# A change to a kernel

A Trainium2 kernel in raw Bass. Each change is traced through the code before it is run; then its result is given, and at the end why.

## The inputs

From the reference program:

~~~python
kernel_name = 'mk_xattn_ffn_d1_seqx_r8_4f8848'
~~~

The reference program's inputs, by name, type and shape:

~~~text
x: float32 [4, 256, 256]
ctx_1024: float32 [4, 256, 128]
L0_xattn_in_proj_w: float32 [256, 128]
L0_xattn_conv_w: float32 [256, 4]
L0_xattn_conv_b: float32 [256]
L0_xattn_x_proj_w: float32 [40, 256]
L0_xattn_dt_proj_w: float32 [256, 8]
L0_xattn_dt_proj_b: float32 [256]
L0_xattn_A_log: float32 [256, 16]
L0_xattn_D: float32 [256]
L0_ffn_sw1: float32 [2, 256, 176]
L0_ffn_sb1: float32 [2, 176]
L0_ffn_sw2: float32 [2, 176, 256]
L0_ffn_sb2: float32 [2, 256]
L0_ffn_rw1: float32 [32, 256, 176]
L0_ffn_rb1: float32 [32, 176]
L0_ffn_rw2: float32 [32, 176, 256]
L0_ffn_rb2: float32 [32, 256]
L0_ffn_router_w: float32 [256, 32]
L0_ffn_router_b: float32 [32]
~~~

## The kernel

This version passes the check below. Parts that the changes do not touch are left out, as marked.

~~~python
from contextlib import ExitStack
import concourse.bass as bass
from concourse import mybir
F32 = mybir.dt.float32
F32R = mybir.dt.float32r
BF16 = mybir.dt.bfloat16
ALU = mybir.AluOpType
ACT = mybir.ActivationFunctionType
AX = mybir.AxisListType
P = 128
B, L, DX = 4, 256, 256
DC_IN = 128
KD = DX // P
NS, DR, KC = 16, 8, 4
NR, NSH, HID, TOPK = 32, 2, 176, 6
NT_S = -(-NSH * HID // P)
NT_R = NR * HID // P
NT = NT_S + NT_R
PAIRS = [[0, 1], [2]] + [[t, t + 1] for t in range(NT_S, NT, 2)]
NP = len(PAIRS)
NPR = NT_R // 2
NC = NS // 2
GROW = 16
GEXP = P // GROW
NG = NR // GEXP
NPART = HID // GROW
NBC = 2 * NS
NXA = NBC + DR
EPS = 1e-5
LOWEST = -3.0e38
HUGE = 3.0e38
WCH = 4
NW = -(-NT // WCH)
WRING = 4
BRING = 4
PAR = {}
# ... lines 37 to 41 left out
NPAR = _at
NPAR_EARLY = PAR["cb"][1]
ZB = 4
SKEW = 3
RING = 6
B2_AT = 4
SINGLE0 = NP - NPR
BURING = 4
UNITS = [(("bu", _c, _k), max(2 * _c + _k - 1, 0)) for _c in range(NC) for _k in range(KD)]
for _c in range(NC):
    for _k in range(KD):
        _u = 2 * _c + _k
        UNITS += [(("decay", _c, _k), max(_u - 1, 0)), (("scan", _c, _k), _u),
                  (("prod", _c, _k), _u), (("fold", _c, _k), _u)]
ZGATE = [("stats", 2), ("rs1", 3), ("nb1", 4), ("zz", 5), ("ez1", 6), ("ez2", 7), ("ez3", 8), ("zmul", 10)]
BACK = [("yfold", 16), ("x1", 17), ("x1s", 18), ("mean", 19), ("centre", 19), ("sq", 19), ("sqs", 19), ("var", 20), ("r2", 20), ("norm", 20), ("logits", 21),
        ("xh", 21), ("xl", 21), ("top", 21), ("ex", 22), ("gates", 22), ("turn", 23)]
THIS = UNITS + ZGATE + BACK
NEXT = [("xin", 14), ("cv0", 15), (("taps", 1, KC), 16), ("econv", 17), ("uclip", 17), ("usig", 18), ("u", 19), ("xall", 20),
        ("dtl", 21), ("dt", 21), ("sp", 22), ("over", 22), ("delta", 23)]
BEHIND = ("var", "logits", "xall", "dt", "turn")
HEAD = [(("warm", None, 11), 0), ("xin", 0), (("warm", None, 16), 0), ("cv0", 0), (("taps", 1, KC), 0), (("warm", "conv_done", 6), 0), ("econv", 0), ("uclip", 0),
        (("warm", "uclip_done", 8), 0), ("usig", 0), ("w1h", 0), ("w1l", 0), (("warm", "usig_done", 4), 0), ("u", 0), ("stats", 0), ("xall", 0),
        ("dtl", 0), ("w1h", 0), ("w1l", 0), ("dt", 0), ("sp", 0), ("over", 0), ("rs1", 0), ("w1h", 0), ("delta", 0), ("nb1", 0)]
HEAD += [(("bu", 0, _k), 0) for _k in range(KD)]
for _c in range(NC):
    HEAD += [(("decay", _c, _k), 0) for _k in range(KD)]
    HEAD += [(("bu", _c + 1, _k), 0) for _k in range(KD)] if _c + 1 < NC else []
    HEAD += [("w1l", 0)] if _c in (1, 3, 5, 6, 7) else []
    HEAD += [(n, 0) for n in ((), (), ("zz",), ("ez1",), ("ez2",), ("ez3",), ("zmul",), ())[_c]]
    HEAD += [("w1h", 0)] if _c in (1, 2, 4, 5) else []
    HEAD += [("xin", 1), ("cv0", 1)] if _c == NC - 1 else []
    for _k in range(KD):
        HEAD += [(("scan", _c, _k), 0), (("prod", _c, _k), 0)]
    HEAD += [(("sum", _c - 1), 0)] if _c else []
HEAD += [("w1h", 0), ("w1l", 0), (("warm", None, 12), 0), (("sum", NC - 1), 0), ("w1h", 0), ("w1l", 0), ("w1h", 0), ("w1l", 0),
         (("taps", 1, 2), 1), (("warm", None, 22), 0), ("w1h", 0), ("x1", 0), ("mean", 0), (("warm", None, 13), 0), (("taps", 2, 3), 1),
         ("centre", 0), ("sq", 0), ("w1l", 0), (("taps", 3, KC), 1), ("var", 0), ("econv", 1), ("uclip", 1), ("r2", 0),
         (("warm", None, 31), 0), ("norm", 0), ("usig", 1), ("xh", 0), ("logits", 0), ("w1h", 0), ("w1l", 0), ("u", 1), ("xl", 0),
         ("top", 0), ("ex", 0), ("xall", 1), ("gates", 0), ("dtl", 1)]
OPEN = [[("dt", 1), ("sp", 1), ("over", 1), ("delta", 1)],
        [("spread", 0), ("turn", 0)],
        [("acc_free", 0)] +
        [(n, 1) for n in (("bu", 0, 0), ("decay", 0, 0), ("bu", 0, 1), ("decay", 0, 1), ("bu", 1, 0), ("scan", 0, 0), ("prod", 0, 0),
                          ("decay", 1, 0), ("bu", 1, 1), ("scan", 0, 1), ("prod", 0, 1), ("decay", 1, 1), ("scan", 1, 0),
                          ("prod", 1, 0), ("fold", 1, 0), "stats")]]
SPLIT = []
BIG = 2.0 ** 63
def xattn_ffn_kernel(nc: bass.Bass, xT_d, xr_d, ctx_d, par_d, small_d, w1_d, w2_d, bc_d, gates_d, out_d):
    ctx = ExitStack()
    with ctx:
        def sb(name, shape, dt=F32):
            return ctx.enter_context(nc.sbuf_tensor(name, shape, dt))
        def ps(name, shape, dt=F32):
            return ctx.enter_context(nc.psum_tensor(name, shape, dt))
        def sem(name):
            return ctx.enter_context(nc.semaphore(name))
# ... lines 99 to 102 left out
        w1h = sb("w1h", [P, NT, KD * P], F32R)
        w1l = sb("w1l", [P, NT, KD * P], F32R)
        w2 = sb("w2", [P, RING, 2, DX])
        with nc.sbuf_tensor("bt", [P, BRING, 2, L], F32) as bt, nc.sbuf_tensor("ct", [P, BRING, 2, L], F32) as ct:
# ... lines 107 to 111 left out
        def pv(name):
            return par[:, PAR[name][0]:PAR[name][1]]
        win, cb, dtb, dd, rb, b1, ident = (pv(n) for n in ("win", "cb", "dtb", "dd", "rb", "b1", "ident"))
# ... lines 115 to 126 left out
        rs1 = sb("rs1", [P, KD])
        nb1 = sb("nb1", [P, KD])
        cv = sb("cv", [P, KD, L])
        e1 = sb("e1", [P, KD, L])
        u = sb("u", [P, KD, L])
        xd = sb("xd", [NXA, L])
        delta = sb("delta", [P, KD, L])
        du = sb("du", [P, KD, L])
# ... lines 135 to 139 left out
        dtl = xd[NBC:NXA, :]
        sp, ez = e1, cv
        y = pr[:, :, 0:L]
        xs, sq = ya[:, :, L:2 * L], y
        wide = ya[:, :, 0:L]
        x1s, sqs = ya[:, 0, 0:L], ya[:, 1, 0:L]
        r2, n1, n2 = pr[:, 0, L:2 * L], pr[:, 1, L:2 * L], pr[:, 0, 0:L]
        xh = sb("xh", [P, 2, KD, L], F32R)
        xl = sb("xl", [P, 2, KD, L], F32R)
# ... lines 149 to 164 left out
        acc = ps("acc", [P, KD, L])
        dA = [ps(f"dA{k}", [P, 2, L]) for k in range(KD)]
        xdt, xc = dA
# ... lines 168 to 171 left out
        ld_w1 = [sem(f"ld_w1_{i}") for i in range(WRING)]
        ld_b = [sem(f"ld_b_{i}") for i in range(BRING)]
        ld_c = [sem(f"ld_c_{i}") for i in range(BRING)]
        ld_w2 = [sem(f"ld_w2_{i}") for i in range(RING)]
        ld_g = [sem(f"ld_g_{i}") for i in range(2)]
        w1h_done, w1l_done = sem("w1h_done"), sem("w1l_done")
        dve_front_step, dve_z_step, dve_back_step, dve_router_step = (sem(n) for n in ("dve_front_step", "dve_z_step",
                                                                                        "dve_back_step",
                                                                                        "dve_router_step"))
        act_front_step, act_z_step = sem("act_front_step"), sem("act_z_step")
        aexp_done, aneg_done, const_done = sem("aexp_done"), sem("aneg_done"), sem("const_done")
        names = ["xin_done", "conv_done", "econv_done", "u_done", "xall_done", "dtl_done", "bc_spilled", "dt_done", "abs_done", "wide_done", "half_done", "half_added", "spread_done",
                 "v_done", "sp_done", "delta_done", "zz_done", "ez_done", "zmul_done", "bu_done", "da_ready",
                 "scan_done", "prod_done", "y_folded", "x1_done", "x1_halved", "sq_halved", "xs_done", "mean_done", "sq_done", "xc_done", "var_done", "r2_done",
                 "xh_done", "xl_done", "logits_done", "nm_done", "ex_done", "g34_done", "turned", "gates_done",
                 "z_ready", "relu_done", "hg_done", "ot_done", "stored", "spilled", "lnvar_done", "aggr_done", "rs1_done", "nb1_done",
                 "cv0_done", "y_added", "uclip_done", "usig_done", "hh_done", "hl_done", "w2h_done", "w2l_done",
                 "l2_done", "ones_done"]
        S = {n: sem(n) for n in names}
        block = ctx.enter_context(nc.Block())
        def wait_w2(eng, b, p):
            eng.wait_ge(ld_w2[p % RING], b * (16 * NP // RING) + 16 * (p // RING + 1))
        def wait_bc(eng, ld, b, c):
            eng.wait_ge(ld[c % BRING], b * (16 * NC // BRING) + 16 * (c // BRING + 1))
        def flat(t):
            return t[:, :, :].rearrange("p a b -> p (a b)")
        class Steps:
            def __init__(self, eng, s, per):
                self.eng, self.s, self.n, self.per, self.base = eng, s, per, per, 0
            def start(self, b):
                assert self.n == self.per, self.n
                self.n, self.base = 0, b * self.per
            def did(self, ins):
                ins.then_inc(self.s, 1)
                self.n += 1
            def wait(self):
                self.eng.wait_ge(self.s, self.base + self.n)
            def then(self, ins):
                self.did(ins)
                self.wait()
        def run(eng, pair, step):
            def beside(b, p, this=True, later=True):
                return ([(n, b + 1) for n, at in THIS if this and at == p] +
                        [(n, b + 2) for n, at in NEXT if later and at == p])
# ... lines 216 to 230 left out
        def before(b, p, d):
            return (b, p - d) if p >= d else (b - 1, p - d + NP)
        def exists(b, p, d):
            return not (type(b) is int and b == 0 and p < d)
        def split(b, p):
            return p in SPLIT or (type(b) is int and b == B - 1)
        def nth_split(b, p):
            return b * len(SPLIT) + sum(split(b, q) for q in range(p + 1))
        def final_batch(b):
            return type(b) is int and b == B - 1
        def total(b, k):
            return dA[0][:, 0, :] if k and final_batch(b) else acc[:, k, :]
        def first(b):
            return type(b) is int and b == 0
        def xin(b):
            return z[ZB - 1] if type(b) is int and b == 1 else misc
        def newton(b):
            return (z[1][:, 0, :], z[2][:, 0, :]) if first(b) else (n1, n2)
        def products(b, c):
            return (pr, ya)[c % 2] if first(b) else (pr if c else ya)
        @block.sync
        def _(eng):
            eng.dma_start(par[:, 0:NPAR_EARLY], par_d[:, 0:NPAR_EARLY]).then_inc(ld_early, 16)
            eng.dma_start(ctxT[:, 0], ctx_d[:, 0]).then_inc(ld_early, 16)
            eng.dma_start(xr[:, 0], xr_d[:, 0]).then_inc(ld_xr, 16)
            eng.dma_start(par[:, NPAR_EARLY:], par_d[:, NPAR_EARLY:]).then_inc(ld_par, 16)
# ... lines 257 to 259 left out
            def load_w1(i):
                a, e = i * WCH, min(NT, (i + 1) * WCH)
                if i >= WRING:
                    eng.wait_ge(w1l_done, i - WRING + 1)
                eng.dma_start(stage[:, i % WRING, 0:(e - a) * KD * P].rearrange("p (t m) -> p t m", m=KD * P),
                              w1_d[:, a:e, :]).then_inc(ld_w1[i % WRING], 16)
            def spill_bc(b):
                eng.wait_ge(S["dtl_done"], b + 1)
                eng.dma_start(bc_d[b % 2], xd[0:NBC, :]).then_inc(S["bc_spilled"], 16)
            def load_bc(b, c):
                if b * NC + c >= BRING:
                    eng.wait_ge(S["prod_done"], (b * NC + c - BRING + 1) * KD)
                else:
                    eng.wait_ge(S["bc_spilled"], 16)
                if c == 0:
                    eng.wait_ge(S["bc_spilled"], 16 * b + 16)
                for row, dst, ld in ((2 * c, bt, ld_b), (NS + 2 * c, ct, ld_c)):
                    eng.dma_start(dst[:, c % BRING], bc_d[b % 2, row:row + 2, :].rearrange(
                        "(o n) l -> o n l", o=1).broadcast_to([P, 2, L])).then_inc(ld[c % BRING], 16)
            def load_w2(p):
                t, n = PAIRS[p][0], len(PAIRS[p])
                eng.dma_start(w2[:, p % RING, 0:n, :], w2_d[:, t:t + n, :]).then_inc(ld_w2[p % RING], 16)
            def load_xr(b):
                eng.dma_start(xr[:, b % 2], xr_d[:, b]).then_inc(ld_xr, 16)
            def store(b):
                eng.wait_ge(S["ot_done"], b + 2)
                eng.dma_start(out_d[:, :, b, :], x1[:, b % 2]).then_inc(S["stored"], 16)
            def next_w2(b, p):
                eng.wait_ge(S["l2_done"], b * NP + p + 1)
                load_w2((p + RING) % NP)
            def load_gates(b, half):
                for g in (2 * half, 2 * half + 1):
                    eng.dma_start(gt[:, g, :], gates_d[b % 2, g * GEXP:(g + 1) * GEXP, :].rearrange(
                        "(e o) l -> e o l", o=1).broadcast_to([GEXP, GROW, L])).then_inc(ld_g[half], 16)
            for i in range(3):
                load_w1(i)
            eng.dma_start(ctxT[:, 1], ctx_d[:, 1]).then_inc(ld_ctx, 16)
            spill_bc(0)
            load_bc(0, 0)
            load_bc(0, 1)
            load_w1(3)
            load_bc(0, 2)
            load_bc(0, 3)
            load_w1(4)
            load_w1(5)
            load_bc(0, 4)
            load_bc(0, 5)
            load_w1(6)
            load_bc(0, 6)
            load_w1(7)
            load_bc(0, 7)
            for p in range(RING):
                load_w2(p)
# ... lines 313 to 318 left out
            for b in range(B):
# ... lines 320 to 327 left out
                for p in range(NP):
# ... lines 329 to 346 left out
                    if p == 6 and b == 0:
                        eng.wait_ge(S["xin_done"], 2)
                        for f in range(2, B):
                            eng.dma_start(ctxT[:, f % 2], ctx_d[:, f]).then_inc(ld_ctx, 16)
# ... lines 351 to 353 left out
                    elif b:
                        next_w2(b - 1, p - SKEW + NP)
            eng.wait_ge(S["half_added"], 1)
            eng.dma_start(out_d[:, 0, B - 1, :], x1[:, (B - 1) % 2, 0, :]).then_inc(S["stored"], 16)
            eng.wait_ge(S["ot_done"], B + 1)
# ... lines 359 to 361 left out
        def _(pe):
            def sum_states(c):
                for k in range(KD):
                    for j in range(2):
                        if j == 0:
                            pe.wait_ge(S["prod_done"], c * KD + k + 1)
                        mm = pe.matmul(acc[:, k, :], ident, (pr, ya)[c % 2][:, k, j * L:(j + 1) * L],
                                       start=c + k + j == 0, stop=c == NC - 1 and j == 1, skip_group_check=True)
                mm.then_inc(S["y_added"], 1)
            def step(name, b):
                if name[0] == "sum":
# ... lines 373 to 379 left out
                elif name == "xin":
# ... lines 381 to 387 left out
                    for k in range(KD):
                        mm = pe.matmul(xin(b)[:, k, :], win[:, k * P:(k + 1) * P], ctxT[:, b % 2, :], start=True, stop=True)
                    mm.then_inc(S["xin_done"], 1)
                elif name == "xall":
                    if first(b):
                        pe.wait_ge(ld_par, 32)
                    else:
                        pe.wait_ge(S["prod_done"], b * NC * KD)
                    pe.wait_ge(S["u_done"], b + 1)
                    for k in range(KD):
                        mm = pe.matmul(xdt[0:NXA, 0, :], xall[:, k, :], u[:, k, :], start=k == 0, stop=k == KD - 1)
                    mm.then_inc(S["xall_done"], 1)
                elif name == "dt":
                    pe.wait_ge(S["dtl_done"], b + 1)
                    for k in range(KD):
                        mm = pe.matmul(xdt[:, k, :], dtw[:, k * P:(k + 1) * P], dtl, start=True, stop=True)
                    mm.then_inc(S["dt_done"], 1)
                elif name == "mean":
                    if first(b):
                        pe.wait_ge(const_done, 3)
                    if first(b):
                        pe.wait_ge(S["x1_done"], 1)
                        for k in range(KD):
                            mm = pe.matmul(misc[:, 0, :], meanw[:], x1[:, 0, k, :], start=k == 0, stop=k == KD - 1)
                    else:
                        pe.wait_ge(S["x1_halved"], b)
                        mm = pe.matmul(misc[:, 0, :], meanw[:], x1s, start=True, stop=True)
                    mm.then_inc(S["mean_done"], 1)
                elif name == "var":
                    if first(b):
                        pe.wait_ge(S["sq_done"], 1)
                        for k in range(KD):
                            mm = pe.matmul(misc[:, 0, :], meanw[:], sq[:, k, :], start=k == 0, stop=k == KD - 1)
                    else:
                        pe.wait_ge(S["sq_halved"], b)
                        mm = pe.matmul(misc[:, 0, :], meanw[:], sqs, start=True, stop=True)
                    mm.then_inc(S["var_done"], 1)
                elif name == "spread":
                    pe.wait_ge(S["wide_done"], 1)
                    for g in range(2):
                        for t in range(2):
                            mm = pe.matmul(acc[:, g, t * P:(t + 1) * P], wide[:, t, g * P:(g + 1) * P], ident,
                                           start=True, stop=True)
                    mm.then_inc(S["spread_done"], 1)
                elif name == "acc_free":
                    pe.wait_ge(ld_g[0], 32)
                elif name == "turn":
                    pe.wait_ge(S["g34_done"], b + 1)
                    for t in range(2):
                        mm = pe.matmul(misc[0:NR + NSH, 1, t * P:(t + 1) * P], g34[:, t, :], ident, start=True, stop=True)
                    mm.then_inc(S["turned"], 1)
                elif name == "logits":
                    pe.wait_ge(S["xs_done"], b + 1)
                    for t in range(2):
                        for k in range(KD):
                            mm = pe.matmul(misc[:, t, 0:NR], xs[:, k, t * P:(t + 1) * P], rw[:, k, :],
                                           start=k == 0, stop=k == KD - 1)
                    mm.then_inc(S["logits_done"], 1)
            def second_layer(b, p):
                if split(b, p):
# ... lines 448 to 457 left out
                for i, k in order:
# ... lines 459 to 465 left out
                        for n, (weights, h) in enumerate(parts):
# ... lines 467 to 469 left out
                            if last and final_batch(b) and k == 0:
                                mm.then_inc(S["half_done"], 1)
                mm.then_inc(S["l2_done"], 1)
                if p == B2_AT:
                    for k in range(KD):
                        pe.matmul(total(b, k), b2x[:, k * P:(k + 1) * P], gT[:], start=False, stop=False,
                                  skip_group_check=True)
            def pair(b, p, beside):
# ... lines 478 to 481 left out
                for i, t in enumerate(PAIRS[p]):
                    if t % WCH == 0:
                        pe.wait_ge(w1l_done, t // WCH + 1)
                    for k in range(KD):
# ... lines 486 to 489 left out
                        mm = pe.matmul(z[p % ZB][:, i, :], w1h[:, t, one], xh_, start=False, stop=k == KD - 1)
                mm.then_inc(S["z_ready"], 1)
                for name, at in beside:
                    if name not in BEHIND:
# ... lines 494 to 503 left out
        def _(act):
# ... lines 505 to 507 left out
            def split_w1(n):
                for i in todo[:n]:
                    a, e = i * WCH, min(NT, (i + 1) * WCH)
                    act.wait_ge(ld_w1[i % WRING], 16 * (i // WRING + 1))
                    act.activation(w1h[:, a:e, :].rearrange("p t m -> p (t m)"), stage[:, i % WRING, 0:(e - a) * KD * P],
                                   ACT.Copy).then_inc(w1h_done, 1)
                del todo[:n]
            def step(name, b):
                if name == "cv0":
                    fr.start(b)
                    if first(b):
                        act.wait_ge(ld_early, 32)
                    else:
                        act.wait_ge(S["zmul_done" if type(b) is int and b == 1 else "ez_done"], b)
                    act.wait_ge(S["xin_done"], b + 1)
                    for k in range(KD):
                        ins = act.activation(cv[:, k, :], xin(b)[:, k, :], ACT.Identity, scale=cw[:, k, KC - 1:KC],
                                             bias=cb[:, k:k + 1])
                    ins.then_inc(S["cv0_done"], 1)
                elif name == "econv":
                    act.wait_ge(S["conv_done"], b + 1)
                    act.activation(e1[:], cv[:], ACT.Exp, scale=-1.0).then_inc(S["econv_done"], 1)
                elif name == "usig":
                    if first(b):
                        act.wait_ge(ld_par, 32)
                        act.activation(aneg[:], pv("alog"), ACT.Exp).then_inc(aexp_done, 1)
                    act.wait_ge(S["uclip_done"], b + 1)
                    fr.then(act.activation(e1[:], e1[:], ACT.Ln))
                    act.activation(e1[:], e1[:], ACT.Exp, scale=-1.0).then_inc(S["usig_done"], 1)
                elif name == "dtl":
                    act.wait_ge(S["xall_done"], b + 1)
                    if not first(b):
                        act.wait_ge(S["bc_spilled"], 16 * b)
                        act.wait_ge(S["dt_done"], b)
                    act.activation(xd[:], xdt[0:NXA, 0, :], ACT.Copy).then_inc(S["dtl_done"], 1)
                elif name == "sp":
                    act.wait_ge(S["dt_done"], b + 1)
                    for k in range(KD):
                        ins = act.activation(sp[:, k, :], xdt[:, k, :], ACT.Abs, bias=dtb[:, k:k + 1])
                    ins.then_inc(S["abs_done"], 1)
                    act.wait_ge(S["abs_done"], b + 1)
                    fr.then(act.activation(sp[:], sp[:], ACT.Exp, scale=-1.0))
                    act.activation(sp[:], sp[:], ACT.Ln, bias=1.0).then_inc(S["sp_done"], 1)
                elif name[0] == "decay":
                    c, k = name[1:]
                    if c:
                        act.wait_ge(S["prod_done"], (b * NC + c - 1) * KD + k + 1)
                    else:
                        act.wait_ge(S["delta_done"], b + 1)
                        if first(b):
                            act.wait_ge(aneg_done, 1)
                            act.wait_ge(const_done, 3)
                    act.activation(dA[k][:, :, 0:1], zeros, ACT.Copy)
                    for j in range(2):
                        n = k * NS + 2 * c + j
                        ins = act.activation(dA[k][:, j, 1:L], delta[:, k, 1:L], ACT.Exp,
                                             scale=aneg[:, n:n + 1])
                    ins.then_inc(S["da_ready"], 1)
                elif name == "w1h":
                    split_w1(1)
                elif name == "rs1":
                    zs.start(b)
                    act.wait_ge(S["aggr_done"], b + 1)
                    zs.then(act.activation(rs1[:], mv[:, :, 1], ACT.Ln, bias=epsc[:]))
                    act.activation(rs1[:], rs1[:], ACT.Exp, scale=-0.5).then_inc(S["rs1_done"], 1)
                elif name == "zz":
                    act.wait_ge(S["nb1_done"], b + 1)
                    for k in range(KD):
                        ins = act.activation(sz[:, k, :], xr[:, b % 2, k, :], ACT.Identity, scale=rs1[:, k:k + 1],
                                             bias=nb1[:, k:k + 1])
                    ins.then_inc(S["zz_done"], 1)
                elif name == "ez1":
                    act.wait_ge(S["zz_done"], b + 1)
                    act.wait_ge(S["u_done"], b + 1)
                    zs.did(act.activation(ez[:], sz[:], ACT.Exp, scale=-1.0))
                elif name == "ez2":
                    zs.wait()
                    zs.did(act.activation(ez[:], ez[:], ACT.Ln, bias=1.0))
                elif name == "ez3":
                    zs.wait()
                    act.activation(ez[:] if first(b) else misc[:], ez[:], ACT.Exp, scale=-1.0).then_inc(S["ez_done"], 1)
                elif name == "sq":
                    act.wait_ge(S["xc_done"], b + 1)
                    act.activation(sq, xc[:], ACT.Square).then_inc(S["sq_done"], 1)
                elif name == "r2":
                    act.wait_ge(S["var_done"], b + 1)
                    act.activation(r2, misc[:, 0, :], ACT.Ln, bias=epsc[:]).then_inc(S["lnvar_done"], 1)
                    act.wait_ge(S["lnvar_done"], b + 1)
                    act.activation(r2, r2, ACT.Exp, scale=-0.5).then_inc(S["r2_done"], 1)
                elif name == "xh":
                    act.wait_ge(S["xs_done"], b + 1)
                    act.activation(xh[:, b % 2], xs, ACT.Copy).then_inc(S["xh_done"], 1)
                elif name == "spread":
                    act.wait_ge(S["spread_done"], 1)
                    act.activation(gt[:, 0:2, :], acc[:], ACT.Copy).then_inc(ld_g[0], 32)
                elif name == "turn":
                    act.wait_ge(S["turned"], b + 1)
                    act.activation(gT[:], misc[0:NR + NSH, 1, :], ACT.Copy).then_inc(S["gates_done"], 1)
                elif name == "ex":
                    act.wait_ge(S["nm_done"], b + 1)
# ... lines 608 to 610 left out
            def pair(b, p, beside):
# ... lines 612 to 617 left out
                if split(b, p):
                    n = len(PAIRS[p])
                    wait_w2(act, b, p)
                    act.activation(w2h[:, p % 4, 0:n, :], w2[:, p % RING, 0:n, :], ACT.Copy).then_inc(S["w2h_done"], 1)
                for name, at in beside:
                    step(name, at)
            def upper_h(b, p):
                n = len(PAIRS[p])
                act.wait_ge(S["hg_done"], b * NP + p + 1)
                act.activation(hh[:, p % SKEW, 0:n], hg[:, p % 4, 0:n], ACT.Copy).then_inc(S["hh_done"], 1)
            run(act, pair, step)
            act.wait_ge(S["l2_done"], B * NP - SKEW)
            upper_h(B - 1, NP - 1)
        @block.vector
        def _(dve):
# ... lines 633 to 640 left out
            def step(name, b):
                if name[0] == "taps":
                    if name[1] == 1:
                        fr.start(b)
                        if first(b):
                            dve.wait_ge(ld_early, 32)
                        dve.wait_ge(S["xin_done"], b + 1)
                        dve.wait_ge(S["cv0_done"], b + 1)
                    for s in range(*name[1:]):
                        if s > 1:
                            fr.wait()
                        for k in range(KD):
                            ins = dve.scalar_tensor_tensor(cv[:, k, s:], xin(b)[:, k, 0:L - s],
                                                           cw[:, k, KC - 1 - s:KC - s], cv[:, k, s:],
                                                           ALU.mult, ALU.add)
                            if s < KC - 1:
                                fr.did(ins)
                    if name[2] == KC:
                        ins.then_inc(S["conv_done"], 1)
                elif name == "uclip":
                    dve.wait_ge(S["econv_done"], b + 1)
                    dve.tensor_scalar(e1[:], e1[:], BIG, 1.0, ALU.min, ALU.add).then_inc(S["uclip_done"], 1)
                elif name == "u":
                    if first(b):
                        dve.wait_ge(ld_par, 32)
                        dve.wait_ge(aexp_done, 1)
                        dve.tensor_scalar(aneg[:], aneg[:], -1.0, None, ALU.mult).then_inc(aneg_done, 1)
                    dve.wait_ge(S["usig_done"], b + 1)
                    dve.tensor_tensor(u[:], cv[:], e1[:], ALU.mult).then_inc(S["u_done"], 1)
                elif name == "over":
                    dve.wait_ge(S["abs_done"], b + 1)
                    for k in range(KD):
                        fr.did(dve.tensor_scalar(xdt[:, k, :], xdt[:, k, :], dtb[:, k:k + 1], 0.0, ALU.add, ALU.max))
                elif name == "delta":
                    dve.wait_ge(S["sp_done"], b + 1)
                    fr.wait()
                    fr.then(dve.tensor_tensor(delta[:], xdt[:], sp[:], ALU.add))
                    dve.tensor_tensor(du[:], delta[:], u[:], ALU.mult).then_inc(S["delta_done"], 1)
                elif name[0] == "scan":
                    c, k = name[1:]
                    nth = (b * NC + c) * KD + k + 1
                    dve.wait_ge(S["bu_done"], nth)
                    dve.wait_ge(S["da_ready"], nth)
                    dve.tensor_tensor_scan(flat(dA[k]), flat(dA[k]), bu[:, (c * KD + k) % BURING, :], 0.0, ALU.mult,
                                           ALU.add).then_inc(S["scan_done"], 1)
                elif name[0] == "prod":
                    c, k = name[1:]
                    wait_bc(dve, ld_c, b, c)
                    if c > 1:
                        if first(b):
                            dve.wait_ge(S["y_added"], c - 1)
                        else:
                            dve.wait_ge(S["y_folded"], ((b - 1) * NC + c - 2) * KD + k + 1)
                    if type(b) is int and (b, c) == (1, 0):
                        dve.wait_ge(S["spread_done"], 1)
                    dve.wait_ge(S["scan_done"], (b * NC + c) * KD + k + 1)
                    dve.tensor_tensor(products(b, c)[:, k, :], flat(dA[k]), flat(ct[:, c % BRING]),
                                      ALU.mult).then_inc(S["prod_done"], 1)
                elif name == "stats":
                    zs.start(b)
# ... lines 701 to 708 left out
                elif name == "nb1":
                    dve.wait_ge(S["rs1_done"], b + 1)
                    dve.scalar_tensor_tensor(nb1[:], mv[:, :, 0], -1.0, rs1[:], ALU.mult,
                                             ALU.mult).then_inc(S["nb1_done"], 1)
                elif name == "zmul" and not first(b):
                    dve.wait_ge(S["ez_done"], b + 1)
                    dve.tensor_tensor(sz[:], sz[:], misc[:], ALU.mult).then_inc(S["zmul_done"], 1)
                elif name == "x1":
                    bk.start(b)
# ... lines 718 to 728 left out
                    bk.then(dve.tensor_tensor(xc[:], xc[:], sz[:], ALU.mult))
                    dve.tensor_tensor(x1[:, b % 2], xc[:], x1[:, b % 2], ALU.add).then_inc(S["x1_done"], 1)
                elif name == "centre":
                    dve.wait_ge(S["mean_done"], b + 1)
                    dve.tensor_tensor(xc[:], x1[:, b % 2], misc[:, 0:1, :].broadcast_to([P, KD, L]),
                                      ALU.subtract).then_inc(S["xc_done"], 1)
                elif name == "norm":
# ... lines 736 to 741 left out
                    dve.tensor_tensor(xs, xc[:], n2.rearrange("p (o l) -> p o l", o=1).broadcast_to([P, KD, L]),
                                      ALU.mult).then_inc(S["xs_done"], 1)
                elif name == "xl":
                    dve.wait_ge(S["xh_done"], b + 1)
                    dve.tensor_tensor(xl[:, b % 2], xs, xh[:, b % 2].bitcast(F32), ALU.subtract).then_inc(S["xl_done"], 1)
                elif name == "top":
                    own.start(b)
# ... lines 749 to 754 left out
                    own.wait()
                    dve.tensor_scalar(nm[:], m8[:, :, 0], -1.0, None, ALU.mult).then_inc(S["nm_done"], 1)
                elif name == "gates":
                    own.then(dve.memset(m8[:, :, TOPK:8], LOWEST))
# ... lines 759 to 767 left out
                    if first(b):
                        for t in range(2):
                            ins = dve.tensor_scalar(wide[:, t, :].rearrange("p (e o) -> p e o", o=GROW),
                                                    em[:, t, 0:2 * GEXP].rearrange("p (e o) -> p e o", o=1).broadcast_to(
                                                        [P, 2 * GEXP, GROW]), rsm[:, t:t + 1], None, ALU.mult)
                        ins.then_inc(S["wide_done"], 1)
                    for t in range(2):
                        ins = dve.tensor_scalar(g34[:, t, 0:NR], em[:, t, :], rsm[:, t:t + 1], None, ALU.mult)
# ... lines 776 to 792 left out
            def lower_h(b, p):
                n = len(PAIRS[p])
                dve.wait_ge(S["hh_done"], nth_split(b, p))
                dve.tensor_tensor(hl[:, p % SKEW, 0:n], hg[:, p % 4, 0:n], hh[:, p % SKEW, 0:n].bitcast(F32),
                                  ALU.subtract).then_inc(S["hl_done"], 1)
            def final(b):
                dve.wait_ge(S["l2_done"], b * NP + NP)
                dve.tensor_tensor(x1[:, b % 2], acc[:], x1[:, b % 2], ALU.add).then_inc(S["ot_done"], 1)
            run(dve, pair, step)
            dve.wait_ge(S["l2_done"], B * NP - SKEW)
            lower_h(B - 1, NP - 1)
            e = (B - 1) % 2
            dve.wait_ge(S["half_done"], 1)
            dve.tensor_tensor(x1[:, e, 0, :], total(B - 1, 0), x1[:, e, 0, :], ALU.add).then_inc(S["half_added"], 1)
            dve.wait_ge(S["l2_done"], B * NP)
            dve.tensor_tensor(x1[:, e, 1, :], total(B - 1, 1), x1[:, e, 1, :], ALU.add).then_inc(S["ot_done"], 1)
        @block.gpsimd
        def _(pool):
            todo = list(range(NW))
            def split_w1(n):
                for i in todo[:n]:
                    a, e = i * WCH, min(NT, (i + 1) * WCH)
                    pool.wait_ge(w1h_done, i + 1)
                    pool.tensor_tensor(w1l[:, a:e, :].rearrange("p t m -> p (t m)"),
                                       stage[:, i % WRING, 0:(e - a) * KD * P],
                                       w1h[:, a:e, :].rearrange("p t m -> p (t m)").bitcast(F32),
                                       ALU.subtract).then_inc(w1l_done, 1)
                del todo[:n]
            def step(name, b):
                if name == "w1l":
                    split_w1(1)
                elif name == "zmul" and first(b):
                    pool.wait_ge(S["ez_done"], 1)
                    pool.tensor_tensor(sz[:], sz[:], ez[:], ALU.mult).then_inc(S["zmul_done"], 1)
                elif name[0] == "bu":
                    c, k = name[1:]
                    r = (c * KD + k) % BURING
                    if c == 0:
                        pool.wait_ge(S["delta_done"], b + 1)
                    if c * KD + k >= BURING or not first(b):
                        pool.wait_ge(S["scan_done"], (b * NC + c) * KD + k + 1 - BURING)
                    wait_bc(pool, ld_b, b, c)
                    pool.tensor_tensor(bu[:, r, :].rearrange("p (j l) -> p j l", j=2), bt[:, c % BRING],
                                       du[:, k:k + 1, :].broadcast_to([P, 2, L]), ALU.mult).then_inc(S["bu_done"], 1)
                elif name[0] == "fold":
                    c, k = name[1:]
                    if c:
                        pool.wait_ge(S["prod_done"], (b * NC + c) * KD + k + 1)
                        if c > 1:
                            pool.wait_ge(S["y_folded"], ((b - 1) * NC + c - 2) * KD + k + 1)
                        pool.tensor_tensor(ya[:, k, :], ya[:, k, :], pr[:, k, :], ALU.add).then_inc(S["y_folded"], 1)
                elif name == "yfold":
                    for k in range(KD):
                        pool.wait_ge(S["y_folded"], ((b - 1) * NC + NC - 2) * KD + k + 1)
                        pool.tensor_tensor(y[:, k, :], ya[:, k, 0:L], ya[:, k, L:2 * L],
                                           ALU.add).then_inc(S["y_folded"], 1)
                elif name == "x1s":
                    pool.wait_ge(S["y_folded"], b * NC * KD)
                    pool.wait_ge(S["x1_done"], b + 1)
                    pool.tensor_tensor(x1s, x1[:, b % 2, 0, :], x1[:, b % 2, 1, :], ALU.add).then_inc(S["x1_halved"], 1)
                elif name == "sqs":
                    pool.wait_ge(S["sq_done"], b + 1)
                    pool.tensor_tensor(sqs, sq[:, 0, :], sq[:, 1, :], ALU.add).then_inc(S["sq_halved"], 1)
            def pair(b, p, beside):
                for name, at in beside:
                    step(name, at)
                if split(b, p):
                    n = len(PAIRS[p])
                    pool.wait_ge(S["w2h_done"], nth_split(b, p))
                    pool.tensor_tensor(w2l[:, p % 4, 0:n, :], w2[:, p % RING, 0:n, :],
                                       w2h[:, p % 4, 0:n, :].bitcast(F32), ALU.subtract).then_inc(S["w2l_done"], 1)
            run(pool, pair, step)
def kernel(**inputs):
# ... lines 866 to 868 left out
    def get(n):
        return np.asarray(inputs[n])
    def halves(a):
        return a.reshape((KD, P) + a.shape[1:]).swapaxes(0, 1)
# ... lines 873 to 893 left out
    def put(name, a):
        par[:, PAR[name][0]:PAR[name][1]] = a.reshape(P, -1)
# ... lines 896 to 921 left out
    args = [nc.dram_tensor(k, a.shape, mybir.dt.from_np(a.dtype), kind="ExternalInput").ap() for k, a in arrays.items()]
    out = nc.dram_tensor("out_0", (P, KD, B, L), F32, kind="ExternalOutput").ap()
    bc = nc.dram_tensor("bc", (2, 2 * NS, L), F32).ap()
    gates = nc.dram_tensor("gates", (2, NR, L), F32).ap()
# ... lines 926 to 930 left out
~~~

## The check

Each version is built for the chip and then run in the instruction-level simulator with its race detector on. The run must end, and the outputs must be finite and agree with the reference within bounds. A version can fail by a data race, a semaphore race, a deadlock, NaN or inf, wrong values, a read of memory that it has not written, or a refusal by the build. The simulator fills memory that was never written with NaN and refuses most reads of bytes that still belong to an earlier tile.

## Change 1, to the kernel above

~~~diff
--- before.py
+++ after.py
@@ -62,22 +62,24 @@
 BEHIND = ("var", "logits", "xall", "dt", "turn")
 HEAD = [(("warm", None, 11), 0), ("xin", 0), (("warm", None, 16), 0), ("cv0", 0), (("taps", 1, KC), 0), (("warm", "conv_done", 6), 0), ("econv", 0), ("uclip", 0),
         (("warm", "uclip_done", 8), 0), ("usig", 0), ("w1h", 0), ("w1l", 0), (("warm", "usig_done", 4), 0), ("u", 0), ("stats", 0), ("xall", 0),
-        ("dtl", 0), ("w1h", 0), ("w1l", 0), ("dt", 0), ("sp", 0), ("over", 0), ("rs1", 0), ("w1h", 0), ("delta", 0), ("nb1", 0)]
+        ("dtl", 0), ("w1h", 0), ("w1l", 0), ("dt", 0), ("rows", 0), ("sp", 0), ("over", 0), ("bt0", 0), ("delta", 0)]
 HEAD += [(("bu", 0, _k), 0) for _k in range(KD)]
 for _c in range(NC):
     HEAD += [(("decay", _c, _k), 0) for _k in range(KD)]
     HEAD += [(("bu", _c + 1, _k), 0) for _k in range(KD)] if _c + 1 < NC else []
     HEAD += [("w1l", 0)] if _c in (1, 3, 5, 6, 7) else []
-    HEAD += [(n, 0) for n in ((), (), ("zz",), ("ez1",), ("ez2",), ("ez3",), ("zmul",), ())[_c]]
-    HEAD += [("w1h", 0)] if _c in (1, 2, 4, 5) else []
+    HEAD += [(n, 0) for n in (("ct0", "rs1"), ("nb1",), ("zz",), ("ez1",), ("ez2",), ("ez3",), ("zmul",), ())[_c]]
+    HEAD += [("w1h", 0)] if _c in (0, 1, 2, 4, 5) else []
+    HEAD += [(("warm", None, 9), 0)] if _c > 4 else []
     HEAD += [("xin", 1), ("cv0", 1)] if _c == NC - 1 else []
     for _k in range(KD):
         HEAD += [(("scan", _c, _k), 0), (("prod", _c, _k), 0)]
     HEAD += [(("sum", _c - 1), 0)] if _c else []
 HEAD += [("w1h", 0), ("w1l", 0), (("warm", None, 12), 0), (("sum", NC - 1), 0), ("w1h", 0), ("w1l", 0), ("w1h", 0), ("w1l", 0),
          (("taps", 1, 2), 1), (("warm", None, 22), 0), ("w1h", 0), ("x1", 0), ("mean", 0), (("warm", None, 13), 0), (("taps", 2, 3), 1),
-         ("centre", 0), ("sq", 0), ("w1l", 0), (("taps", 3, KC), 1), ("var", 0), ("econv", 1), ("uclip", 1), ("r2", 0),
-         (("warm", None, 31), 0), ("norm", 0), ("usig", 1), ("xh", 0), ("logits", 0), ("w1h", 0), ("w1l", 0), ("u", 1), ("xl", 0),
+         ("centre", 0), ("sq", 0), ("w1l", 0), (("taps", 3, KC), 1), ("var", 0), ("econv", 1), ("w1h", 0), ("w1l", 0),
+         ("uclip", 1), ("r2", 0),
+         (("warm", None, 31), 0), ("norm", 0), ("usig", 1), ("xh", 0), ("logits", 0), ("u", 1), ("xl", 0),
          ("top", 0), ("ex", 0), ("xall", 1), ("gates", 0), ("dtl", 1)]
 OPEN = [[("dt", 1), ("sp", 1), ("over", 1), ("delta", 1)],
         [("spread", 0), ("turn", 0)],
@@ -180,7 +182,7 @@
                                                                                         "dve_router_step"))
         act_front_step, act_z_step = sem("act_front_step"), sem("act_z_step")
         aexp_done, aneg_done, const_done = sem("aexp_done"), sem("aneg_done"), sem("const_done")
-        names = ["xin_done", "conv_done", "econv_done", "u_done", "xall_done", "dtl_done", "bc_spilled", "dt_done", "abs_done", "wide_done", "half_done", "half_added", "spread_done",
+        names = ["xin_done", "conv_done", "econv_done", "u_done", "xall_done", "dtl_done", "bc_spilled", "dt_done", "abs_done", "rows_done", "delta1_done", "du0_done", "wide_done", "half_done", "half_added", "spread_done",
                  "v_done", "sp_done", "delta_done", "zz_done", "ez_done", "zmul_done", "bu_done", "da_ready",
                  "scan_done", "prod_done", "y_folded", "x1_done", "x1_halved", "sq_halved", "xs_done", "mean_done", "sq_done", "xc_done", "var_done", "r2_done",
                  "xh_done", "xl_done", "logits_done", "nm_done", "ex_done", "g34_done", "turned", "gates_done",
@@ -244,6 +246,8 @@
             return type(b) is int and b == 0
         def xin(b):
             return z[ZB - 1] if type(b) is int and b == 1 else misc
+        def e_of(b):
+            return acc if type(b) is int and b == 1 else e1
         def newton(b):
             return (z[1][:, 0, :], z[2][:, 0, :]) if first(b) else (n1, n2)
         def products(b, c):
@@ -295,7 +299,6 @@
                 load_w1(i)
             eng.dma_start(ctxT[:, 1], ctx_d[:, 1]).then_inc(ld_ctx, 16)
             spill_bc(0)
-            load_bc(0, 0)
             load_bc(0, 1)
             load_w1(3)
             load_bc(0, 2)
@@ -397,6 +400,12 @@
                     for k in range(KD):
                         mm = pe.matmul(xdt[0:NXA, 0, :], xall[:, k, :], u[:, k, :], start=k == 0, stop=k == KD - 1)
                     mm.then_inc(S["xall_done"], 1)
+                elif name == "rows":
+                    for row, bank in ((0, z[1]), (NS, z[2])):
+                        for j in range(2):
+                            mm = pe.matmul(bank[:, j, :], ident[0:NBC, row + j:row + j + 1].broadcast_to([NBC, P]), xd[0:NBC, :],
+                                           start=True, stop=True)
+                        mm.then_inc(S["rows_done"], 1)
                 elif name == "dt":
                     pe.wait_ge(S["dtl_done"], b + 1)
                     for k in range(KD):
@@ -424,6 +433,7 @@
                     mm.then_inc(S["var_done"], 1)
                 elif name == "spread":
                     pe.wait_ge(S["wide_done"], 1)
+                    pe.wait_ge(S["usig_done"], 2)
                     for g in range(2):
                         for t in range(2):
                             mm = pe.matmul(acc[:, g, t * P:(t + 1) * P], wide[:, t, g * P:(g + 1) * P], ident,
@@ -526,13 +536,13 @@
                     ins.then_inc(S["cv0_done"], 1)
                 elif name == "econv":
                     act.wait_ge(S["conv_done"], b + 1)
-                    act.activation(e1[:], cv[:], ACT.Exp, scale=-1.0).then_inc(S["econv_done"], 1)
+                    act.activation(e_of(b)[:], cv[:], ACT.Exp, scale=-1.0).then_inc(S["econv_done"], 1)
                 elif name == "usig":
                     if first(b):
                         act.wait_ge(ld_par, 32)
                         act.activation(aneg[:], pv("alog"), ACT.Exp).then_inc(aexp_done, 1)
                     act.wait_ge(S["uclip_done"], b + 1)
-                    fr.then(act.activation(e1[:], e1[:], ACT.Ln))
+                    fr.then(act.activation(e1[:], e_of(b)[:], ACT.Ln))
                     act.activation(e1[:], e1[:], ACT.Exp, scale=-1.0).then_inc(S["usig_done"], 1)
                 elif name == "dtl":
                     act.wait_ge(S["xall_done"], b + 1)
@@ -553,7 +563,10 @@
                     if c:
                         act.wait_ge(S["prod_done"], (b * NC + c - 1) * KD + k + 1)
                     else:
-                        act.wait_ge(S["delta_done"], b + 1)
+                        if first(b) and k == 0:
+                            act.wait_ge(S["delta1_done"], 1)
+                        else:
+                            act.wait_ge(S["delta_done"], b + 1)
                         if first(b):
                             act.wait_ge(aneg_done, 1)
                             act.wait_ge(const_done, 3)
@@ -565,6 +578,12 @@
                     ins.then_inc(S["da_ready"], 1)
                 elif name == "w1h":
                     split_w1(1)
+                elif name == "bt0":
+                    act.wait_ge(S["rows_done"], 1)
+                    act.activation(bt[:, 0], z[1][:], ACT.Copy).then_inc(ld_b[0], 16)
+                elif name == "ct0":
+                    act.wait_ge(S["rows_done"], 2)
+                    act.activation(ct[:, 0], z[2][:], ACT.Copy).then_inc(ld_c[0], 16)
                 elif name == "rs1":
                     zs.start(b)
                     act.wait_ge(S["aggr_done"], b + 1)
@@ -659,7 +678,7 @@
                         ins.then_inc(S["conv_done"], 1)
                 elif name == "uclip":
                     dve.wait_ge(S["econv_done"], b + 1)
-                    dve.tensor_scalar(e1[:], e1[:], BIG, 1.0, ALU.min, ALU.add).then_inc(S["uclip_done"], 1)
+                    dve.tensor_scalar(e_of(b)[:], e_of(b)[:], BIG, 1.0, ALU.min, ALU.add).then_inc(S["uclip_done"], 1)
                 elif name == "u":
                     if first(b):
                         dve.wait_ge(ld_par, 32)
@@ -674,8 +693,15 @@
                 elif name == "delta":
                     dve.wait_ge(S["sp_done"], b + 1)
                     fr.wait()
-                    fr.then(dve.tensor_tensor(delta[:], xdt[:], sp[:], ALU.add))
-                    dve.tensor_tensor(du[:], delta[:], u[:], ALU.mult).then_inc(S["delta_done"], 1)
+                    if first(b):
+                        fr.then(dve.tensor_tensor(delta[:, 0, :], xdt[:, 0, :], sp[:, 0, :], ALU.add))
+                        dve.tensor_tensor(du[:, 0, :], delta[:, 0, :], u[:, 0, :], ALU.mult).then_inc(S["du0_done"], 1)
+                        dve.tensor_tensor(delta[:, 1, :], xdt[:, 1, :], sp[:, 1, :], ALU.add).then_inc(S["delta1_done"], 1)
+                        dve.wait_ge(S["delta1_done"], 1)
+                        dve.tensor_tensor(du[:, 1, :], delta[:, 1, :], u[:, 1, :], ALU.mult).then_inc(S["delta_done"], 1)
+                    else:
+                        fr.then(dve.tensor_tensor(delta[:], xdt[:], sp[:], ALU.add))
+                        dve.tensor_tensor(du[:], delta[:], u[:], ALU.mult).then_inc(S["delta_done"], 1)
                 elif name[0] == "scan":
                     c, k = name[1:]
                     nth = (b * NC + c) * KD + k + 1
@@ -828,7 +854,7 @@
                     c, k = name[1:]
                     r = (c * KD + k) % BURING
                     if c == 0:
-                        pool.wait_ge(S["delta_done"], b + 1)
+                        pool.wait_ge(S["du0_done" if first(b) and k == 0 else "delta_done"], 1 if first(b) and k == 0 else b + 1)
                     if c * KD + k >= BURING or not first(b):
                         pool.wait_ge(S["scan_done"], (b * NC + c) * KD + k + 1 - BURING)
                     wait_bc(pool, ld_b, b, c)
~~~

### Trace

1. The hunks in order.
 - HEAD: adds `rows`, `bt0` and `ct0`; moves `rs1` and `nb1` into trips c=0 and c=1. The third early `w1h` goes to c=0, `("warm", None, 9)` is added for c>4, and the last `w1h`/`w1l` move up behind `econv 1`.
 - Semaphores: `rows_done`, `delta1_done`, `du0_done`.
 - `e_of`: `acc` for b=1, else `e1`; used in `econv`, `usig`, `uclip`.
 - Sync: `load_bc(0, 0)` removed.
 - PE: `rows` writes z[1] and z[2]; `spread` waits on `usig_done` 2.
 - ACT: `decay` gate for (0,0); `bt0` and `ct0` copy into slot 0 and add 16 to `ld_b[0]` and `ld_c[0]`.
 - DVE: `delta` split into halves for b=0. Pool: `bu` (0,0) waits on `du0_done`.

2. Weight chunks. NT_S = ceil(352/128) = 3, NT_R = 44, NT = 47, NW = 12. Before: `w1h` 3 early + 4 in trips + 5 in the tail = 12. After: 2 + 5 + 5 = 12. `w1l` stays 2 + 5 + 5 = 12. The third `w1l` (c=1) waits `w1h_done` 3; ACT issues the third `w1h` in c=0, whose stage load is among the unconditional `load_w1(0..2)`.

3. Can the sync queue now jam? `load_bc(0,1..3)` need only `bc_spilled` 16. `load_w1(4)` and `load_w1(5)` need `w1l_done` 1 and 2, both early. `load_bc(0,4)` needs `prod_done` 2, `load_bc(0,5)` needs 4, then `load_w1(6)` needs `w1l_done` 3 from pool trip 1. Before that `w1l`, pool does bu(2,k), wanting `scan_done` 1 and 2 and slot 2, all available. `load_w1(7)` needs `w1l_done` 4, issued in c=3 after bu(4,k), whose slot `load_bc(0,4)` fills earlier in the queue. No cycle.

4. The moved tail chunk: ACT now waits for chunk 11 before `r2`. Its ring slot needs `w1l_done` 8, and eleven `w1l` precede it on pool. The loads of chunks 8 to 11 stand in omitted sync lines (313-318 or nearby), so any other gate on them is unseen.

5. `rows` operands. `ident[0:NBC, row + j:row + j + 1].broadcast_to([NBC, P])` is a [32,128] stationary with every column equal to unit vector row+j; the moving operand is `xd[0:NBC, :]`, [32,256]. The output is row row+j on all 128 partitions: rows 0,1 into z[1] and 16,17 into z[2]. The removed DMA took `(2 * c, bt)` and `(NS + 2 * c, ct)` at c=0: the same rows. Both operands are fp32 in SBUF starting at partition 0, with 256 output columns inside one bank. `ident` is waited for by `xall` (`ld_par` 32) earlier on PE; `xd` by `dt` (`dtl_done` 1).

6. Does start=True for j=1 spoil j=0? The Trainium skill's PSUM page says `first_mm` clears bits of the bank, not data. Each half is one matmul with no accumulation, so both remain.

7. Who else touches z[1], z[2]? `newton(0)` writes them on DVE in `norm`, long after: scan(1,0) waits `da_ready` 3, raised by ACT after `ct0` in its queue, and ct0's own completion is covered by `prod(0,0)` waiting `ld_c[0]` ≥ 16. For `bt0`, bu(0,0) waits `ld_b[0]` and the scan waits `bu_done`. PE pair 1 comes later still.

8. Which bank does `warm` write? Its body is left out. The passing order narrows it: warm 12 sits between sum(6) and sum(7), and warm 22 runs around `x1`, excluding acc; warm 12 can run beside scan(7,k), excluding dA; warm 22 overlaps taps on z[3]; warm 31 overlaps `r2` on misc and `norm` on z[1], z[2]. Of the tiles shown z[0] remains, idle through c=5..7. The extra 9 meet nothing printed.

9. Next overwrite of `xd`: `dtl` 1 waits `bc_spilled` 16 and `dt_done` 1, and `rows` comes after `dt`, so `dt_done` does not cover its reads. ACT already waited `rows_done` 2 in `ct0`, earlier in its queue, which covers all four matmuls.

10. Slot-0 semaphores. `ld_b[0]`: ACT 16, then DMA (0,4) to 32, then (1,0) to 48; `wait_bc(1,0)` expects 32+16 = 48. Can DMA (0,4) satisfy a wait meant for 16? It is issued after `prod_done` 2; prod(0,1) needs scan(0,1), which needs bu(0,1), so both pool waits have passed, and both DVE waits for `ld_c[0]` also. The same chain protects the bytes of bt and ct slot 0 against the refill. A compute increment above 1 on a load semaphore already appears as `.then_inc(ld_g[0], 32)`, where ACT also stands in for loads; here the increment arrives with the copy's completion.

11. What lies under bt/ct outside their `with` scope is in omitted lines. The former DMA was ordered behind `dtl_done` 1 and the spill; the new copies are ordered behind `dtl` on ACT's own path and behind `rows`, so the write is no earlier relative to the front.

12. Split `delta`. DVE steps of `fr`: taps 4, over 2, delta 1 = 7 in either branch. delta[:,0] is waited by `fr.then` before du0; delta1 is waited before du1. The VectorE page warns that a DRAIN does not make a same-engine read safe; each read here has its wait. Decay (0,0) overwrites dA[0], which is xdt: are all readers done? `delta1_done` 1 marks the read of xdt[:,1], issued after the completed read of xdt[:,0]. ACT's own `Abs` reads were waited by `abs_done`. Decay (0,1) keeps `delta_done` 1, after delta[:,1]. bu(0,0) reads du[:,0] after `du0_done`; bu(0,1) waits `delta_done`. Each new semaphore has one increment.

13. `acc` as scratch. Writers before: sums 0..7; reader: `x1 0`. `econv 1` on ACT follows `sq 0`, which waits `xc_done` ← centre ← `mean_done` ← `x1_done`. So acc's contents are consumed first, given that x1's omitted acc read is awaited before its final add; the printed `bk.then` chain fits that. Then DVE `uclip` waits `econv_done` 2 and ACT `Ln` waits `uclip_done` 2. `Ln` moves acc into e1, waits through `fr.then`, and `Exp` stays in e1, where `u` reads it. e1 also held sp(0), whose readers ended before scanning. ScalarE and VectorE access PSUM in fp32 here, which the skill allows.

14. The next acc writer is `spread` on PE, now behind `usig_done` 2, after the `Ln` read. `usig 1` is in HEAD and depends on no PE step after `spread`, so no deadlock. `acc_free` follows spread before layer two.

15. `rs1`/`nb1` delay: DVE's nb1 (c=1) waits for ACT's rs1 (c=0), which waits `aggr_done` from `stats`; `zz` at c=2 waits nb1. ACT's decay(1,k) needs prod(0,k), issued on DVE before nb1. No loop; `zs` counts are unchanged.

16. Weighing: no printed line gives an unordered access, a miscount or a cycle. The riskiest access is acc as batch 1's scratch, closed by the `xc_done` chain in front and `pe.wait_ge(S["usig_done"], 2)` behind. Residual doubt lies in omitted lines (the warm target, the load gate of chunk 11, the builder's view of the step-0 stationary). The forecast is a pass.

Verdict before the run: it passes the check (chance of passing: 86 in 100).

### Result

The version passed the check. It also gave the right result on a Trainium2 chip.

## Why change 1 passed

A near version failed with a data race:

~~~text
PsumBankConflict: PSUM bank conflict (core 0): Activation WRITE(dA0) and the earlier DVE READ(dA0) both use PSUM bank 5, partitions 0-31, and nothing orders them: the earlier instruction is DVE instruction #25 and engine Activation is only synchronized with DVE instructions through #24.
Prior Instruction I-3307 : DVE TensorTensor out=[dt.float32@delta_set+256:[[512, 128], [1, 256]]] in=[dt.float32@dA0_set+256:[[512, 128], [1, 256]], dt.float32@e1_set+256:[[512, 128], [1, 256]]] op=AluOpType.add  update:S[dve_front_step]++1
[cut]
~~~

From that version to this one:

~~~diff
--- before.py
+++ after.py
@@ -183,5 +183,5 @@
         act_front_step, act_z_step = sem("act_front_step"), sem("act_z_step")
         aexp_done, aneg_done, const_done = sem("aexp_done"), sem("aneg_done"), sem("const_done")
-        names = ["xin_done", "conv_done", "econv_done", "u_done", "xall_done", "dtl_done", "bc_spilled", "dt_done", "abs_done", "rows_done", "delta0_done", "du0_done", "wide_done", "half_done", "half_added", "spread_done",
+        names = ["xin_done", "conv_done", "econv_done", "u_done", "xall_done", "dtl_done", "bc_spilled", "dt_done", "abs_done", "rows_done", "delta1_done", "du0_done", "wide_done", "half_done", "half_added", "spread_done",
                  "v_done", "sp_done", "delta_done", "zz_done", "ez_done", "zmul_done", "bu_done", "da_ready",
                  "scan_done", "prod_done", "y_folded", "x1_done", "x1_halved", "sq_halved", "xs_done", "mean_done", "sq_done", "xc_done", "var_done", "r2_done",
@@ -565,5 +565,5 @@
                     else:
                         if first(b) and k == 0:
-                            act.wait_ge(S["du0_done"], 1)
+                            act.wait_ge(S["delta1_done"], 1)
                         else:
                             act.wait_ge(S["delta_done"], b + 1)
@@ -695,8 +695,8 @@
                     fr.wait()
                     if first(b):
-                        dve.tensor_tensor(delta[:, 0, :], xdt[:, 0, :], sp[:, 0, :], ALU.add).then_inc(S["delta0_done"], 1)
-                        dve.wait_ge(S["delta0_done"], 1)
+                        fr.then(dve.tensor_tensor(delta[:, 0, :], xdt[:, 0, :], sp[:, 0, :], ALU.add))
                         dve.tensor_tensor(du[:, 0, :], delta[:, 0, :], u[:, 0, :], ALU.mult).then_inc(S["du0_done"], 1)
-                        fr.then(dve.tensor_tensor(delta[:, 1, :], xdt[:, 1, :], sp[:, 1, :], ALU.add))
+                        dve.tensor_tensor(delta[:, 1, :], xdt[:, 1, :], sp[:, 1, :], ALU.add).then_inc(S["delta1_done"], 1)
+                        dve.wait_ge(S["delta1_done"], 1)
                         dve.tensor_tensor(du[:, 1, :], delta[:, 1, :], u[:, 1, :], ALU.mult).then_inc(S["delta_done"], 1)
                     else:
~~~

`xdt` is `dA[0]`, so the buffer the first decay overwrites is also the source of both halves of `delta`. Splitting `delta` for batch 0 lets ACT start decay (0,0) early, and that is where the change could most easily break.

The near version released decay (0,0) with `act.wait_ge(S["du0_done"], 1)`. In its DVE order the add reading `xdt[:, 1, :]` came after the increment of `du0_done`. The message names that reader: a DVE add into `delta_set+256` from `dA0_set+256`, updating `dve_front_step`. The text of the conflicting ACT write to `dA0` is cut, but the only printed ACT steps that write `dA[0]` are the decay steps, and decay (0,0) is the one that this wait released.

Here the second-half add carries `.then_inc(S["delta1_done"], 1)` and ACT waits for that. The increment fires on completion of the last read of `xdt`. The first half is covered too: `fr.then` awaits its add before DVE goes on, so `delta[:, 0, :]` is written and `xdt[:, 0, :]` read.

Waiting only for the half that decay reads was not enough, because decay writes both halves of `dA[0]`. The deciding rule, from the message, is that a PSUM write must be ordered after the other engine's earlier read of that bank. The PSUM page of the Trainium skill likewise asks for guarding by bank × quadrant.

The trace in hindsight. The forecast was right. Step 12 decided it: it asked whether all readers of `xdt` are done and closed that with `delta1_done` on the read of `xdt[:,1]`. One sentence in it is false as worded: "Each new semaphore has one increment". `rows_done` gets two, one per bank, and step 9 itself relies on `rows_done` 2; `delta1_done` and `du0_done` do get one each.

Step 8 placed the `warm` target by elimination over partly printed tiles, a guess. Steps 4, 7, 11 and 13 leaned on left-out lines (loads of chunks 8 to 11, `norm` and `pair`, what lies under `bt`/`ct`, the read of `acc` in `x1`). The pass settles that the checker found no fault there and that the build took the broadcast stationary; the separate chip run gave the right result.

To carry over. When one step is split in halves to release another engine sooner, and the released instruction overwrites the split step's source buffer, check that the awaited increment follows the last read of the whole buffer or bank, not only the half the consumer needs.
